# A change to a kernel

A Trainium2 kernel in raw Bass. Each change is traced through the code before it is run; then its result is given, and at the end why.

## The inputs

The reference program's inputs, by name, type and shape:

~~~text
x: float32 [1, 64, 128]
ctx_1024: float32 [1, 6272, 128]
mask_BxSxS2_ff0: float32 [1, 64, 6272]
mask_SxS2_bk1: bool [64, 6272]
L0_xattn_Wq: float32 [128, 128]
L0_xattn_bq: float32 [128]
L0_xattn_Wk: float32 [128, 128]
L0_xattn_bk: float32 [128]
L0_xattn_Wv: float32 [128, 128]
L0_xattn_bv: float32 [128]
L0_xattn_Wo: float32 [128, 128]
L0_xattn_bo: float32 [128]
L0_attn_w_qkv: float32 [128, 384]
L0_attn_w_out: float32 [128, 128]
L0_attn_b_out: float32 [128]
L0_ffn_router_w: float32 [16, 128]
L0_ffn_router_b: float32 [16]
L0_ffn_w1: float32 [512, 128]
L0_ffn_b1: float32 [512]
L0_ffn_w2: float32 [128, 512]
L0_ffn_b2: float32 [128]
L1_xattn_Wq: float32 [128, 128]
L1_xattn_bq: float32 [128]
L1_xattn_Wk: float32 [128, 128]
L1_xattn_bk: float32 [128]
L1_xattn_Wv: float32 [128, 128]
L1_xattn_bv: float32 [128]
L1_xattn_Wo: float32 [128, 128]
L1_xattn_bo: float32 [128]
L1_attn_x_r: float32 [128]
L1_attn_x_w: float32 [128]
L1_attn_x_k: float32 [128]
L1_attn_x_v: float32 [128]
L1_attn_x_a: float32 [128]
L1_attn_x_g: float32 [128]
L1_attn_k_k: float32 [128]
L1_attn_k_a: float32 [128]
L1_attn_r_k: float32 [16, 8]
L1_attn_W_r: float32 [128, 128]
L1_attn_W_k: float32 [128, 128]
L1_attn_W_v: float32 [128, 128]
L1_attn_W_o: float32 [128, 128]
L1_attn_w_lora_a: float32 [128, 64]
L1_attn_w_lora_b: float32 [64, 128]
L1_attn_w_lora_bias: float32 [128]
L1_attn_a_lora_a: float32 [128, 64]
L1_attn_a_lora_b: float32 [64, 128]
L1_attn_a_lora_bias: float32 [128]
L1_attn_g_lora_a: float32 [128, 128]
L1_attn_g_lora_b: float32 [128, 128]
L1_attn_g_lora_bias: float32 [128]
L1_attn_gn_weight: float32 [128]
L1_attn_gn_bias: float32 [128]
L1_ffn_w_gate: float32 [512, 128]
L1_ffn_w_up: float32 [512, 128]
L1_ffn_w_down: float32 [128, 512]
~~~

## The kernel

This version passes the check below. Parts that the changes do not touch are left out, as marked.

~~~python
import numpy as np
import concourse.bass as bass
from concourse import mybir
from contextlib import ExitStack
N, C, T = 64, 128, 6272
H, D = 16, 8
PAIRS = H // 2
TILES = T // 128
BCH, BT = 7, TILES // 7
BW = BT * 128
ACH = 14
# ... lines 12 to 17 stand in the diff
BIG = 1e30
SCALE = float(1.0 / np.sqrt(np.float32(D)))
Q_PART = [0, 1, 2, 0, 1, 0]
K_PART = [0, 0, 0, 1, 1, 2]
QK = len(Q_PART) * 2 * D
QKM = QK + 3
# ... lines 24 to 41 left out
N_CF = _lay([("ident", 128), ("group", 128), ("hmask", 128), ("comb", 18), ("head", H), ("vmask", 128),
             ("cos", N), ("sin", N), ("before", H * H), ("eye8", D)], CF)
CB = {}
N_CB = _lay([("ident", 128), ("rep", 128), ("half", 128), ("spread", 3 * PAIRS * QK)], CB)
def program(nc, x_d, ctx_d, mask0_d, mask1_d, w_d, cols_d, rows_d, cf_d, cb_d, out_d):
    fp32, bf16, u8, i32 = mybir.dt.float32, mybir.dt.bfloat16, mybir.dt.uint8, mybir.dt.int32
    ALU, ACT, AX = mybir.AluOpType, mybir.ActivationFunctionType, mybir.AxisListType
    ctx = ExitStack()
    with ctx:
        def sb(name, shape, dt=fp32):
            return ctx.enter_context(nc.sbuf_tensor(name, shape, dt))
        bank = [ctx.enter_context(nc.psum_tensor(f"bank{i}", [128, 512], fp32)) for i in range(2)]
        wide = [ctx.enter_context(nc.psum_tensor(f"wide{i}", [128, 1024], fp32)) for i in range(2)]
        outb = [ctx.enter_context(nc.psum_tensor(f"outb{i}", [128, 512], fp32)) for i in range(2)]
# ... lines 56 to 58 left out
        cf = sb("cf", [128, N_CF])
        cb = sb("cb", [128, N_CB], bf16)
        ctxT = sb("ctxT", [128, T])
        keys = [sb(f"keys{i}", [128, T], bf16) for i in range(2)]
        mask = sb("mask", [128, T])
        mask_hm = sb("mask_hm", [128, T], bf16)
        mask_lo = sb("mask_lo", [128, T], bf16)
        values = sb("values", [128, TILES, C])
        vpair = [sb(f"vpair{i}", [128, TILES, 32]) for i in range(2)]
        probs = [sb(f"probs{i}", [128, BW]) for i in range(2)]
        kfull = [sb(f"kfull{i}", [128, AW]) for i in range(2)]
        kparts = [sb(f"kparts{i}", [128, 3, AW], bf16) for i in range(2)]
        mrest = [sb(f"mrest{i}", [128, BW]) for i in range(2)]
        qstack = sb("qstack", [128, PAIRS, 128], bf16)
        qparts = sb("qparts", [128, 3, 2, N], bf16)
# ... lines 74 to 77 left out
        mcol = [sb(f"mcol{i}", [128, QKM], bf16) for i in range(2)]
        mres = sb("mres", [128, 2])
        xs = sb("xs", [N, 7, C])
# ... lines 81 to 86 left out
        mhalf = sb("mhalf", [128, N])
# ... lines 88 to 90 left out
        place = {"mask": 0, "ctxT": 0, "values": 0}
        home = {"mask": mask[:, :], "ctxT": ctxT[:, :], "values": values[:, :, :].rearrange("p t c -> p (t c)")}
        def take(where, n, parts=128):
            a = place[where]
            place[where] = a + n
            return home[where][0:parts, a:a + n]
# ... lines 97 to 102 stand in the diff
        qrot = qkrot[:, 0, :]
        kbd = take("mask", H * N)
        prob = take("mask", H * N, N)
        smax = take("mask", H, N)
        probT = take("mask", PAIRS * N).rearrange("p (h n) -> p h n", h=PAIRS)
        v2 = take("mask", C)
# ... lines 109 to 143 left out
        kscr = [nc.dram_tensor(f"key_parts{i}", [3, 128, T], bf16, kind="Internal").ap() for i in range(2)]
        def W(name):
            return w[:, WCOLS[name]]
        def col(name):
            return cols[:, COLS[name]]
        def row(name):
            return rows[:, ROWS[name]]
        def const(name, n=128):
            return cf[0:n, CF[name]]
        def constb(name, n=128):
            return cb[0:n, CB[name]]
        def sem(name):
            return ctx.enter_context(nc.semaphore(name))
        ld_first, ld_rest, ld_mask, ld_bf, ld_mask1, stored = map(sem, (
# ... lines 158 to 168 stand in the diff
        (o_comb, o_norm, o_T, o_Tc, y_proj) = map(sem, ("o_comb", "o_norm", "o_T", "o_Tc", "y_proj"))
        (preset, m_high, m_rest, m_mid, m_parts, m1_ready) = map(sem, (
            "preset", "m_high", "m_rest", "m_mid", "m_parts", "m1_ready"))
        chain = {e: sem(f"{e}_chain") for e in ("dve", "act", "pool")}
        count = {e: 0 for e in chain}
        named = {}
        def once(name):
            if name not in named:
                named[name] = sem(name)
            return named[name]
        def link(which, eng, ins):
            count[which] += 1
            ins.then_inc(chain[which], 1)
            eng.wait_ge(chain[which], count[which])
        def pieces():
# ... lines 184 to 224 stand in the diff
        @block.gpsimd
# ... lines 226 to 239 stand in the diff
                pool.wait_ge(ln_rstd, k + 1)
            def add_bias(k, name):
                pool.wait_ge(x_ready, k)
                if k == 0:
                    pool.wait_ge(ld_first, 64)
# ... lines 245 to 252 stand in the diff
                pool.tensor_tensor(mrest[c % 2][64:128, :], mask[64:128, s], mask_hm[64:128, s],
                                   ALU.subtract).then_inc(m_rest, 1)
                pool.wait_ge(m_mid, c + 1)
                pool.tensor_tensor(mask_lo[64:128, s], mrest[c % 2][64:128, :], mask_hm[64:128, s],
                                   ALU.subtract).then_inc(m_parts, 1)
                pool.wait_ge(m_parts, c + 1)
            def pair_values(L):
# ... lines 260 to 266 stand in the diff
                        vpair[g % 2][:, :, 0:18].rearrange("p t (h e) -> p t h e", e=9)[:, :, :, 0:8],
# ... lines 268 to 280 stand in the diff
            pool.wait_ge(once("kk_sq"), 1)
            pool.tensor_tensor(kk_inv, kk_ss, mhalf[:, :], ALU.pow).then_inc(once("kk_pow"), 1)
            pool.wait_ge(once("kk_pow"), 1)
            pool.wait_ge(once("gn_var"), 1)
            pool.tensor_tensor(gn_rstd, gn_v, mhalf[:, :], ALU.pow).then_inc(once("gn_pow"), 1)
# ... lines 286 to 288 left out
        def _(pe):
            mm = nc.tensor.matmul
            ident = const("ident")
# ... lines 292 to 329 stand in the diff
                if a == 0:
                    pe.wait_ge(k_load[p % 2][0], 96 * (g // 2 + 1))
                if a == CUT // AW:
                    pe.wait_ge(k_load[p % 2][1], 96 * (g // 2 + 1))
                if n >= 2:
                    pe.wait_ge(a_maxed, n - 1)
                mm(bank[a % 2][:, 0:AW], qstack[0:QK, p, :], keys[p % 2][0:QK, a * AW:(a + 1) * AW],
                   start=True, stop=True).then_inc(a_scored, 1)
            def max_rows(L, p):
                g = PAIRS * L + p
                pe.wait_ge(neg_max, g + 1)
                if g >= 2:
# ... lines 342 to 358 stand in the diff
                    if L == 0:
                        mm(u, mask_hm[:, t], constb("rep"), start=False, stop=False)
# ... lines 361 to 367 stand in the diff
                if c == 0:
                    pe.wait_ge(vp_ready, g + 1)
                pe.wait_ge(exped, n + 1)
                for i in range(BT):
                    t = BT * c + i
                    q = 32 * (t % 4)
                    last = mm(outb[p % 2][q:q + 32, 0:128], vpair[p % 2][:, t, :],
                              probs[n % 2][:, 128 * i:128 * i + 128], start=(t < 4), stop=(t >= TILES - 4))
                last.then_inc(pv_done, 1)
            A_PLAN = [3, 3, 3, 3, 2, 0, 0]
            def attention(L):
# ... lines 379 to 401 stand in the diff
                pe.wait_ge(o_saved, PAIRS * (L + 1))
                for h in range(H):
# ... lines 404 to 409 stand in the diff
                nc.tensor.transpose(outb[1][:, 0:N], o[:, :], ident[0:N, 0:N]).then_inc(o_T, 1)
                pe.wait_ge(o_Tc, turn)
# ... lines 412 to 437 stand in the diff
                                           ident[0:N, 0:N])
            last.then_inc(once("self_T"), 1)
            pe.wait_ge(once("self_Tc"), 1)
            for p in range(PAIRS):
                last = mm(bank[1][0:N, 128 + 16 * p:144 + 16 * p], probT[:, p, :], v2[:, 16 * p:16 * p + 16],
# ... lines 443 to 448 stand in the diff
            for f in range(FT):
# ... lines 450 to 455 stand in the diff
                          start=True, stop=True)
            last.then_inc(once("ff_maskT"), 1)
# ... lines 458 to 460 left out
                          start=(f == 0), stop=(f == FT - 1))
            last.then_inc(y_proj, 1)
# ... lines 463 to 468 stand in the diff
            output(1)
            ln_transpose(4)
            pe.wait_ge(once("mixed"), 1)
            for i, name in enumerate(("W_r", "W_k", "W_v")):
                mm(bank[0][:, 64 * i:64 * i + 64], W(name), mix[:, i, :], start=True, stop=True)
            mm(bank[1][0:64, 0:64], W("wla"), mix[:, 3, :], start=True, stop=True)
            mm(bank[1][0:64, 64:128], W("ala"), mix[:, 4, :], start=True, stop=True).then_inc(once("rwkv_proj"), 1)
            pe.wait_ge(once("lora_mid"), 1)
            mm(bank[1][:, 128:192], w[0:64, WCOLS["wlb"]], lmid[:, 0, :], start=True, stop=True)
            mm(bank[1][:, 192:256], w[0:64, WCOLS["alb"]], lmid[:, 1, :], start=True, stop=True).then_inc(once("lora_out"), 1)
            pe.wait_ge(once("rkv_copied"), 1)
            mm(outb[1][:, 0:64], W("gla"), rkv[:, 0, :], start=True, stop=True).then_inc(once("g_mid"), 1)
            pe.wait_ge(once("kk_squared"), 1)
            mm(outb[0][:, 0:64], const("group"), tmpA, start=True, stop=True).then_inc(once("kk_sum"), 1)
            pe.wait_ge(once("g_sig"), 1)
            mm(outb[1][:, 64:128], W("glb"), gsig, start=True, stop=True).then_inc(once("g_out"), 1)
            for i, name in enumerate(("r", "w", "k", "a", "b")):
                pe.wait_ge(once("spread_" + name), 1)
                dst = [wide[0][:, 0:512], wide[0][:, 512:1024], wide[1][:, 0:512], wide[1][:, 512:1024], bank[0][:, 0:512]][i]
                mm(dst, const("group"), diag[:, i, :], start=True, stop=True).then_inc(once("bc_" + name), 1)
            pe.wait_ge(once("rkk"), 1)
            mm(outb[1][:, 128:192], const("group"), tmpB, start=True, stop=True).then_inc(once("bonus_sum"), 1)
# ... lines 491 to 506 left out
            mm(outb[1][:, 192:256], const("group"), oseq, start=True, stop=True).then_inc(once("gn_sum"), 1)
            pe.wait_ge(once("gn_sq"), 1)
            mm(outb[1][:, 256:320], const("group"), tmpA, start=True, stop=True).then_inc(once("gn_sqsum"), 1)
            pe.wait_ge(once("gated"), 1)
            mm(outb[0][0:N, 256:384], gated, W("W_o"), start=True, stop=True).then_inc(y_proj, 1)
# ... lines 512 to 517 stand in the diff
            for f in range(FT):
                last = nc.tensor.transpose(outb[1][:, 64 * f:64 * f + 64], hint[:, 128 * f:128 * f + 128], ident[0:N, 0:N])
            last.then_inc(once("h_intT"), 1)
            pe.wait_ge(once("h_intTc"), 1)
            for f in range(FT):
                last = mm(outb[0][0:N, 256:384], hiT[:, f, :], wq[:, 2, 128 * f:128 * f + 128],
                          start=(f == 0), stop=(f == FT - 1))
            last.then_inc(y_proj, 1)
# ... lines 526 to 548 stand in the diff
                    act.wait_ge(m_parts, c - 1)
                A(mask_hm[:, s], mask[:, s], ACT.Copy).then_inc(m_high, 1)
            def mask_middle(c):
                s = slice(c * BW, (c + 1) * BW)
                act.wait_ge(m_rest, c + 1)
                A(mask_hm[64:128, s], mrest[c % 2][64:128, :], ACT.Copy).then_inc(m_mid, 1)
            def exps(L):
                for n in range(BCH * PAIRS * L, BCH * PAIRS * (L + 1)):
                    act.wait_ge(b_scored, n + 1)
# ... lines 558 to 578 stand in the diff
            act.wait_ge(ld_rest, 32)
            act.wait_ge(x_ready, 1)
# ... lines 581 to 586 stand in the diff
            A(lmid[:, 1, :], bank[1][0:64, 64:128], ACT.Copy).then_inc(once("lora_mid"), 1)
            act.wait_ge(once("lora_out"), 1)
            act.wait_ge(once("neg_bias"), 1)
            for i in range(2):
                last = A(expo[:, i, :], bank[1][:, 128 + 64 * i:192 + 64 * i], ACT.Exp, scale=-1.0, bias=nbias[:, i:i + 1])
            last.then_inc(once("lora_exp"), 1)
            act.wait_ge(once("g_mid"), 1)
            A(gexp, outb[1][:, 0:64], ACT.Exp, scale=-1.0).then_inc(once("g_exp"), 1)
            for i, name in enumerate(("r", "w", "k", "a", "b")):
                act.wait_ge(once("bc_" + name), 1)
                src = [wide[0][:, 0:512], wide[0][:, 512:1024], wide[1][:, 0:512], wide[1][:, 512:1024], bank[0][:, 0:512]][i]
                last = A(along[:, i, :], src, ACT.Copy).then_inc(once("along"), 1)
            for c in range(SEGS - 1):
                act.wait_ge(once("carried"), c + 1)
                A(carryT[:, c, :], bank[c % 2][:, 0:128], ACT.Copy).then_inc(once("carry"), 1)
            act.wait_ge(once("gate_scaled"), 1)
            A(den_, gate_, ACT.Exp, scale=-1.0).then_inc(once("gate_exp"), 1)
        @block.vector
        def _(dve):
            V = nc.vector
            def step(ins):
                link("dve", dve, ins)
            def norm(k, double=False):
# ... lines 610 to 614 left out
                V.tensor_scalar(xn[:, :], x, stat[:, 6:7], stat[:, 9:10], ALU.subtract, ALU.mult).then_inc(ln_norm, 1)
                if k < 5:
                    dve.wait_ge(ln_T, k + 1)
# ... lines 618 to 630 stand in the diff
                step(V.tensor_scalar(qT[:, :], outb[1][:, 0:N], col(f"bq{L}"), SCALE, ALU.add, ALU.mult))
                step(V.tensor_copy(qparts[:, 0, :, :], twice(qT[:, :])))
# ... lines 633 to 641 stand in the diff
                dve.wait_ge(a_scored, n + 1)
                if n >= 2:
                    dve.wait_ge(a_maxed, n - 1)
                m = mask if L == 0 else mask_hm
                V.tensor_tensor_reduce(out=junk[:, a % 2, :], in0=bank[a % 2][:, 0:AW], in1=m[:, a * AW:(a + 1) * AW],
                                       scale=1.0, scalar=-3e38, op0=ALU.add, op1=ALU.max,
                                       accum_out=cmax[p % 2][:, a:a + 1]).then_inc(a_maxed, 1)
            def negate(L, p):
                g = PAIRS * L + p
                mc, mr = mcol[p % 2], mres[:, p % 2:p % 2 + 1]
                dve.wait_ge(a_maxed, ACH * (g + 1))
                step(V.reduce_max(pmax[:, p:p + 1], cmax[p % 2][:, :], AX.X))
                step(V.tensor_scalar(mc[:, QK:QK + 1], pmax[:, p:p + 1], -1.0, None, ALU.mult))
                step(V.scalar_tensor_tensor(out=mr, in0=pmax[:, p:p + 1], scalar=-1.0, in1=mc[:, QK:QK + 1],
                                            op0=ALU.mult, op1=ALU.subtract))
                step(V.tensor_copy(mc[:, QK + 1:QK + 2], mr))
# ... lines 658 to 663 stand in the diff
                V.tensor_copy(outs[:, p, :], outb[p % 2][:, 0:128]).then_inc(o_saved, 1)
# ... lines 665 to 671 stand in the diff
                    for a in range(ACH):
# ... lines 673 to 678 stand in the diff
            def output(L):
                dve.wait_ge(o_comb, L + 1)
                heads = outb[0][0:N, 0:9 * H].rearrange("p (h e) -> p h e", e=9)
                o3 = o[:, :].rearrange("p (h e) -> p h e", e=D)
                step(V.reciprocal(rsum[:, :], heads[:, :, 8]))
                step(V.tensor_tensor(o3, heads[:, :, 0:8], rsum[:, :].unsqueeze(2).broadcast_to([N, H, D]), ALU.mult))
# ... lines 685 to 694 left out
            def residual(k, biased=True):
                dve.wait_ge(y_proj, k)
                if biased:
                    dve.wait_ge(x_res, k)
# ... lines 699 to 714 stand in the diff
            V.tensor_tensor(v2, bank[1][:, 0:128], const("vmask"), ALU.mult)
            V.tensor_tensor(qkrot, proj[:, :, 0, :], turn2("cos"), ALU.mult)
            step(V.tensor_tensor(qksin, proj[:, :, 1, :], turn2("sin"), ALU.mult))
            step(V.tensor_tensor(qkrot, qkrot, qksin, ALU.add))
            V.tensor_tensor(kbd.rearrange("p (h n) -> p h n", h=H), qkrot[:, 1, :].unsqueeze(1).broadcast_to([128, H, N]),
                            const("head").unsqueeze(2).broadcast_to([128, H, N]), ALU.mult).then_inc(once("self_kbd"), 1)
# ... lines 721 to 724 left out
            V.tensor_tensor(p3, s3, smax.unsqueeze(2).broadcast_to([N, H, N]), ALU.subtract).then_inc(once("self_shift"), 1)
# ... lines 726 to 729 left out
            V.tensor_copy(probT, bank[0][:, :].rearrange("p (h n) -> p h n", h=PAIRS)).then_inc(once("self_Tc"), 1)
            dve.wait_ge(once("self_out"), 1)
            V.tensor_tensor(o[:, :].rearrange("p (h e) -> p h e", e=D),
                            bank[1][0:N, 128:256].rearrange("p (h e) -> p h e", e=D),
                            rsum[:, :].unsqueeze(2).broadcast_to([N, H, D]), ALU.mult).then_inc(o_norm, 1)
# ... lines 735 to 744 left out
            step(V.tensor_tensor(even, even, const("before", N), ALU.mult))
            step(V.tensor_tensor(over, over, even, ALU.add))
            step(V.reduce_sum(rank, over3, AX.X))
            V.tensor_scalar(fmask.rearrange("p (i b) -> p i b", i=H), rank.unsqueeze(2).broadcast_to([N, H, INNER // H]),
                            3.5, None, ALU.is_lt).then_inc(once("ff_mask"), 1)
            dve.wait_ge(once("ff_h"), 1)
            step(V.tensor_tensor(hpre.rearrange("p (f n) -> p f n", f=FT),
                                 bank[1][:, 0:256].rearrange("p (f n) -> p f n", f=FT),
                                 col("b1").unsqueeze(2).broadcast_to([128, FT, N]), ALU.add))
# ... lines 754 to 756 left out
            residual(3)
            V.memset(ones, 1.0).then_inc(once("ones"), 1)
# ... lines 759 to 770 stand in the diff
            norm(4)
            x = xnT[:, 0, :]
# ... lines 773 to 775 left out
            step(V.tensor_tensor(delta[:, 1:N], x[:, 0:N - 1], x[:, 1:N], ALU.subtract))
# ... lines 777 to 780 left out
            V.tensor_copy(rkv, bank[0][:, 0:192].rearrange("p (m n) -> p m n", m=3)).then_inc(once("rkv_copied"), 1)
# ... lines 782 to 785 left out
            def spread(i, name, vec):
                V.tensor_tensor(diag[:, i, :].rearrange("p (n j) -> p n j", j=D), vec.unsqueeze(2).broadcast_to([128, N, D]),
                                const("eye8").unsqueeze(1).broadcast_to([128, N, D]), ALU.mult).then_inc(once("spread_" + name), 1)
# ... lines 789 to 805 left out
            V.scalar_tensor_tensor(out=tmpB, in0=r, scalar=col("r_k"), in1=kmix, op0=ALU.mult, op1=ALU.mult).then_inc(once("rkk"), 1)
# ... lines 807 to 818 left out
            before = first
            for s in range(STEPS):
# ... lines 821 to 827 left out
                before = after
# ... lines 829 to 875 left out
            V.tensor_scalar(gate_, bank[0][0:N, :], am[:, 6:7], None, ALU.mult).then_inc(once("gate_scaled"), 1)
# ... lines 877 to 887 left out
            V.scalar_tensor_tensor(out=xs[:, 6, :], in0=outb[0][0:N, 256:384], scalar=am[:, 6:7], in1=xs[:, 5, :],
                                   op0=ALU.mult, op1=ALU.add).then_inc(x_ready, 1)
def constants():
# ... lines 891 to 913 left out
    spread = np.zeros((128, 3, PAIRS, QK), np.float32)
    for j, part in enumerate(Q_PART):
# ... lines 916 to 920 left out
def kernel(**inputs):
# ... lines 922 to 932 left out
    parts = {
# ... lines 934 to 941 left out
    for L in range(2):
# ... lines 943 to 955 left out
    cf, cb = constants()
# ... lines 957 to 971 left out
~~~

## The check

Each version is built for the chip and then run in the instruction-level simulator with its race detector on. The run must end, and the outputs must be finite and agree with the reference within bounds. A version can fail by a data race, a semaphore race, a deadlock, NaN or inf, wrong values, a read of memory that it has not written, or a refusal by the build. The simulator fills memory that was never written with NaN and refuses most reads of bytes that still belong to an earlier tile.

## Change 1, to the kernel above

~~~diff
--- before.py
+++ after.py
@@ -12,6 +12,7 @@
 AW = T // ACH
 CUT = 6 * AW
 VG = (TILES + 3) // 4
+UNITS = ACH + VG
 INNER = 512
 FT = INNER // 128
 STEPS, SEGS = 8, N // 8
@@ -97,6 +98,7 @@
         wq = take("mask", 3 * INNER // 2).bitcast(bf16).rearrange("p (m f) -> p m f", m=3)
         wabs, wmean, winv, ones = take("mask", 3), take("mask", 3), take("mask", 3), take("mask", 128)
         wtmp = take("mask", 2 * INNER).rearrange("p (a f) -> p a f", a=2)
+        more_parts = [take("mask", 3 * AW // 2).bitcast(bf16).rearrange("p (j t) -> p j t", j=3) for _ in range(2)]
         begin = place["mask"]
         qkrot = take("mask", 128).rearrange("p (a n) -> p a n", a=2)
         qksin = take("mask", 128).rearrange("p (a n) -> p a n", a=2)
@@ -158,11 +160,11 @@
             "ld_first", "ld_rest", "ld_mask", "ld_bf", "ld_mask1", "stored"))
         ld_ctx = [sem(f"ld_ctx{i}") for i in range(4)]
         k_load = [[sem(f"k_load{s}_{h}") for h in range(2)] for s in range(2)]
-        k_store = [sem(f"k_store{i}") for i in range(2)]
+        k_store = [sem(f"k_store{i}") for i in range(4)]
         (ln_var, ln_rstd, ln_norm, ln_T, ln_xT, x_res, x_ready) = map(sem, (
             "ln_var", "ln_rstd", "ln_norm", "ln_T", "ln_xT", "x_res", "x_ready"))
-        (q_proj, q_split, q_spread, q_stack, k_projd, k_evac, k_cut, v_projd, v_evac) = map(sem, (
-            "q_proj", "q_split", "q_spread", "q_stack", "k_projd", "k_evac", "k_cut", "v_projd", "v_evac"))
+        (q_proj, q_split, q_spread, q_stack, projd, evac, k_cut) = map(sem, (
+            "q_proj", "q_split", "q_spread", "q_stack", "projd", "evac", "k_cut"))
         (a_scored, a_maxed, neg_max, neg_T, q_full, b_scored, exped, pv_done, vp_ready, o_saved) = map(sem, (
             "a_scored", "a_maxed", "neg_max", "neg_T", "q_full", "b_scored", "exped", "pv_done", "vp_ready",
             "o_saved"))
@@ -184,41 +186,77 @@
             return [(0, 4 * AW), (4 * AW, 8 * AW), (8 * AW, 12 * AW), (12 * AW, T)]
         def ctx_piece(c1):
             return (c1 - 1) // (4 * AW)
+        def units():
+            k, v = 0, 0
+            for u in range(UNITS):
+                if k <= v and k < ACH:
+                    yield "k", k
+                    k += 1
+                else:
+                    yield "v", v
+                    v += 1
+        PLAN = list(units())
+        EARLY = 4
+        def unit_bank(L, u):
+            if L == 0:
+                return wide[u % 4 // 2][:, 512 * (u % 2):512 * (u % 2) + 512]
+            if u < EARLY:
+                return bank[u % 2][:, :]
+            return wide[1][:, 512 * (u % 2):512 * (u % 2) + 512]
+        def key_ring(L, i):
+            if L == 0:
+                return kfull[i % 2][:, :], kparts[i % 2][:, :, :], k_store[i % 2], 16 * (i // 2)
+            r = i % 4
+            full = kfull[r][:, :] if r < 2 else mrest[r - 2][:, 0:AW]
+            parts = kparts[r][:, :, :] if r < 2 else more_parts[r - 2]
+            return full, parts, k_store[r], 16 * (i // 4 + (ACH // 2 if r < 2 else 0))
         block = ctx.enter_context(nc.Block())
         @block.sync
         def _(sp):
+            def load_ctx(i):
+                a, b = pieces()[i]
+                sp.dma_start(ctxT[:, a:b], ctx_d[:, a:b]).then_inc(ld_ctx[i], 16)
+            sp.dma_start(xs[:, 0, :], x_d).then_inc(ld_first, 16)
             sp.dma_start(w[:, 0:W_EARLY], w_d[:, 0:W_EARLY]).then_inc(ld_first, 16)
             sp.dma_start(cols[:, :], cols_d).then_inc(ld_first, 16)
-            for i, (a, b) in enumerate(pieces()):
-                sp.dma_start(ctxT[:, a:b], ctx_d[:, a:b]).then_inc(ld_ctx[i], 16)
-                if i == 0:
-                    sp.dma_start(cf[:, :], cf_d).then_inc(ld_first, 16)
-                    sp.dma_start(xs[:, 0, :], x_d).then_inc(ld_first, 16)
-                    sp.dma_start(cb[:, :], cb_d).then_inc(ld_bf, 16)
+            sp.dma_start(cf[:, :], cf_d).then_inc(ld_first, 16)
+            for i in range(4):
+                load_ctx(i)
+            sp.dma_start(cb[:, :], cb_d).then_inc(ld_bf, 16)
             for half in range(2):
                 sp.dma_start(mask[64 * half:64 * half + 64, :], mask0_d).then_inc(ld_mask, 16)
             sp.dma_start(rows[:, :], rows_d.broadcast_to([N, N_ROWS])).then_inc(ld_rest, 16)
             sp.dma_start(w[:, W_EARLY:W_ALL], w_d[:, W_EARLY:W_ALL]).then_inc(ld_rest, 16)
+            def load_keys(L, p, piece):
+                g = PAIRS * L + p
+                a, b = [(0, CUT), (CUT, T)][piece]
+                if g >= 2:
+                    sp.wait_ge(b_scored, BCH * (g - 2) + (3 if piece == 0 else BCH))
+                for j, part in enumerate(K_PART):
+                    sp.dma_start(keys[g % 2][16 * j:16 * j + 16, a:b],
+                                 kscr[L][part, 16 * p:16 * p + 16, a:b]).then_inc(k_load[g % 2][piece], 16)
             for L in range(2):
                 for i in range(ACH):
+                    _, parts, store, before = key_ring(L, i)
                     sp.wait_ge(k_cut, ACH * L + i + 1)
                     sp.dma_start(kscr[L][:, :, i * AW:(i + 1) * AW].rearrange("j p t -> p j t"),
-                                 kparts[i % 2][:, :, :]).then_inc(k_store[i % 2], 16)
-                for i in range(2):
-                    sp.wait_ge(k_store[i], 16 * (ACH // 2) * (L + 1))
+                                 parts).then_inc(store, 16)
+                    if (i + 1) * AW == CUT and L == 0:
+                        sp.wait_ge(k_store[0], 16 * 3)
+                        sp.wait_ge(k_store[1], 16 * 3)
+                        load_keys(0, 0, 0)
+                for i in range(ACH - 4, ACH):
+                    _, _, store, before = key_ring(L, i)
+                    sp.wait_ge(store, before + 16)
                 if L == 1:
                     sp.wait_ge(x_ready, 1)
                     for half in range(2):
                         sp.dma_start(mask_lo[64 * half:64 * half + 64, 0:T // 2].bitcast(i32),
                                      mask1_d).then_inc(ld_mask1, 16)
                 for p in range(PAIRS):
-                    g = PAIRS * L + p
-                    for piece, (a, b) in enumerate([(0, CUT), (CUT, T)]):
-                        if g >= 2:
-                            sp.wait_ge(b_scored, BCH * (g - 2) + (3 if piece == 0 else BCH))
-                        for j, part in enumerate(K_PART):
-                            sp.dma_start(keys[g % 2][16 * j:16 * j + 16, a:b],
-                                         kscr[L][part, 16 * p:16 * p + 16, a:b]).then_inc(k_load[g % 2][piece], 16)
+                    for piece in range(2):
+                        if (L, p, piece) != (0, 0, 0):
+                            load_keys(L, p, piece)
             sp.wait_ge(x_ready, 6)
             sp.dma_start(out_d, xs[:, 6, :]).then_inc(stored, 16)
             sp.wait_ge(stored, 16)
@@ -226,14 +264,6 @@
         def _(pool):
             def fill(ap, value):
                 link("pool", pool, pool.memset(ap, value))
-            fill(mhalf[:, :], -0.5)
-            for i in range(2):
-                fill(vpair[i][:, :, :], 0.0)
-                fill(mcol[i][:, :], 0.0)
-                fill(keys[i][QK:QKM, :], 1.0)
-                fill(vpair[i][:, :, 0:18].rearrange("p t (h e) -> p t h e", e=9)[:, :, :, 8:9], 1.0)
-            pool.memset(mask_lo[0:64, :], 0.0).then_inc(preset, 1)
-            pool.wait_ge(preset, 1)
             def ln_power(k):
                 pool.wait_ge(ln_var, k + 1)
                 pool.tensor_tensor(stat[:, 9:10], stat[:, 8:9], mhalf[0:N, 0:1], ALU.pow).then_inc(ln_rstd, 1)
@@ -245,8 +275,13 @@
                     pool.wait_ge(ld_rest, 32)
                 pool.tensor_tensor(xb[:, :], xs[:, k, :], row(name), ALU.add).then_inc(x_res, 1)
                 pool.wait_ge(x_res, k + 1)
-            pool.wait_ge(ld_first, 64)
+            fill(mhalf[:, :], -0.5)
             ln_power(0)
+            for i in range(2):
+                heads = vpair[i][:, :, 0:18].rearrange("p t (h e) -> p t h e", e=9)
+                fill(vpair[i][:, :, 18:32], 0.0)
+                fill(heads[:, :, :, 8:9], 1.0)
+                fill(mcol[i][:, :], 0.0)
             for c in range(BCH):
                 s = slice(c * BW, (c + 1) * BW)
                 pool.wait_ge(m_high, c + 1)
@@ -260,7 +295,7 @@
                 for p in range(PAIRS):
                     g = PAIRS * L + p
                     if p == 0:
-                        pool.wait_ge(v_evac, VG * (L + 1))
+                        pool.wait_ge(evac, UNITS * (L + 1))
                     if g >= 2:
                         pool.wait_ge(pv_done, BCH * (g - 1))
                     pool.tensor_copy(
@@ -268,13 +303,26 @@
                         values[:, :, 16 * p:16 * p + 16].rearrange("p t (h e) -> p t h e", e=8)
                     ).then_inc(vp_ready, 1)
                     pool.wait_ge(vp_ready, g + 1)
+            def cut_keys(chunks):
+                for i in chunks:
+                    full, parts, store, before = key_ring(1, i)
+                    pool.wait_ge(evac, UNITS + PLAN.index(("k", i)) + 1)
+                    link("pool", pool, pool.tensor_tensor(full, full, parts[:, 0, :], ALU.subtract))
+                    link("pool", pool, pool.tensor_copy(parts[:, 1, :], full))
+                    pool.tensor_tensor(parts[:, 2, :], full, parts[:, 1, :], ALU.subtract).then_inc(k_cut, 1)
+                    pool.wait_ge(k_cut, ACH + i + 1)
             pair_values(0)
+            cut_keys(range(0, 2))
             add_bias(0, "bo0")
+            cut_keys(range(2, 3))
             ln_power(1)
             add_bias(1, "b_out")
+            cut_keys(range(3, 7))
             ln_power(2)
             add_bias(2, "b2")
+            cut_keys(range(7, 9))
             ln_power(3)
+            cut_keys(range(9, ACH))
             pair_values(1)
             add_bias(3, "bo1")
             ln_power(4)
@@ -292,38 +340,47 @@
             def ln_transpose(k):
                 pe.wait_ge(ln_norm, k + 1)
                 nc.tensor.transpose(outb[0][:, 0:N], xn[:, :], ident[0:N, 0:N]).then_inc(ln_T, 1)
-            def project_keys(L):
-                for i in range(ACH):
-                    if L == 0:
-                        pe.wait_ge(ld_ctx[ctx_piece((i + 1) * AW)], 16)
-                    n = ACH * L + i
-                    if n >= 2:
-                        pe.wait_ge(k_evac, n - 1)
-                    mm(bank[i % 2][:, 0:AW], W(f"Wk{L}"), ctxT[:, i * AW:(i + 1) * AW],
-                       start=True, stop=True).then_inc(k_projd, 1)
-            def project_values(L):
-                for g in range(VG):
-                    n = VG * L + g
-                    if g >= 4:
-                        pe.wait_ge(v_evac, n - 3)
-                    u = wide[g % 4 // 2][:, 512 * (g % 2):512 * (g % 2) + 512]
-                    for t in range(4 * g, min(4 * g + 4, TILES)):
-                        last = mm(u[:, 128 * (t % 4):128 * (t % 4) + 128], ctxT[:, 128 * t:128 * t + 128],
+            def project(L, u):
+                kind, i = PLAN[u]
+                n = UNITS * L + u
+                dst = unit_bank(L, u)
+                if L == 0:
+                    pe.wait_ge(ld_ctx[ctx_piece((i + 1) * AW if kind == "k" else min(T, 512 * (i + 1)))], 16)
+                    if u >= 4:
+                        pe.wait_ge(evac, n - 3)
+                elif u >= 2:
+                    pe.wait_ge(evac, n - 1)
+                if kind == "k":
+                    last = mm(dst[:, 0:AW], W(f"Wk{L}"), ctxT[:, i * AW:(i + 1) * AW], start=True, stop=True)
+                else:
+                    for t in range(4 * i, min(4 * i + 4, TILES)):
+                        last = mm(dst[:, 128 * (t % 4):128 * (t % 4) + 128], ctxT[:, 128 * t:128 * t + 128],
                                   W(f"Wv{L}"), start=True, stop=True)
-                    last.then_inc(v_projd, 1)
+                last.then_inc(projd, 1)
+            upto = [0, 0]
+            def more(L, n):
+                for u in range(upto[L], min(upto[L] + n, UNITS)):
+                    if L == 1 and u == 0:
+                        pe.wait_ge(ld_rest, 32)
+                    if L == 1 and u < 2:
+                        pe.wait_ge(a_maxed, ACH * PAIRS)
+                    if L == 1 and u == EARLY:
+                        pe.wait_ge(exped, BCH * PAIRS)
+                    project(L, u)
+                upto[L] = max(upto[L], min(upto[L] + n, UNITS))
             def queries(L):
                 pe.wait_ge(ln_xT, 1 if L == 0 else 4)
                 mm(outb[1][:, 0:N], W(f"Wq{L}"), xnT[:, 0, :], start=True, stop=True).then_inc(q_proj, 1)
+                more(L, 6 if L == 0 else 2)
                 pe.wait_ge(q_split, L + 1)
                 pe.wait_ge(ld_bf, 16)
-                if L == 1:
-                    pe.wait_ge(v_evac, 2 * VG)
                 spread = constb("spread").rearrange("p (i h r) -> p i h r", i=3, r=QK)
                 for p in range(PAIRS):
                     for i in range(3):
-                        last = mm(wide[0][0:QK, 128 * p:128 * p + 128], spread[:, i, p, :], qparts[:, i, :, :],
+                        last = mm(bank[p // 4][0:QK, 128 * (p % 4):128 * (p % 4) + 128], spread[:, i, p, :], qparts[:, i, :, :],
                                   start=(i == 0), stop=(i == 2))
                 last.then_inc(q_spread, 1)
+                more(L, UNITS if L == 0 else 1)
             def pass_a(L, p, a):
                 g = PAIRS * L + p
                 n = ACH * g + a
@@ -342,17 +399,19 @@
                     pe.wait_ge(o_saved, g - 1)
                 mm(outb[p % 2][0:QKM, 128:256], mcol[p % 2][:, :], constb("ident"),
                    start=True, stop=True).then_inc(neg_T, 1)
-            def pass_b(L, p, c):
+            def pass_b(L, p, c, tiles):
                 g = PAIRS * L + p
                 n = BCH * g + c
-                if c == 0:
-                    pe.wait_ge(q_full, g + 1)
+                if 0 in tiles:
+                    if c == 0:
+                        pe.wait_ge(q_full, g + 1)
+                        if p == 0:
+                            pe.wait_ge(evac, UNITS * (L + 1))
                     if g == 0:
-                        pe.wait_ge(m_parts, BCH)
-                        pe.wait_ge(v_evac, VG)
-                if n >= 2:
-                    pe.wait_ge(exped, n - 1)
-                for i in range(BT):
+                        pe.wait_ge(m_parts, c + 1)
+                    if n >= 2:
+                        pe.wait_ge(exped, n - 1)
+                for i in tiles:
                     t = slice(128 * (BT * c + i), 128 * (BT * c + i) + 128)
                     u = wide[n % 2][:, 128 * i:128 * i + 128]
                     mm(u, keys[p % 2][0:QKM, t], qstack[0:QKM, p, :], start=True, stop=False)
@@ -361,7 +420,8 @@
                         last = mm(u, mask_lo[:, t], constb("rep"), start=False, stop=True)
                     else:
                         last = mm(u, mask_hm[:, t], constb("half"), start=False, stop=True)
-                last.then_inc(b_scored, 1)
+                if BT - 1 in tiles:
+                    last.then_inc(b_scored, 1)
             def weigh(L, p, c):
                 g = PAIRS * L + p
                 n = BCH * g + c
@@ -379,23 +439,33 @@
                 pe.wait_ge(q_stack, L + 1)
                 if L == 1:
                     pe.wait_ge(m1_ready, 1)
+                else:
+                    pe.wait_ge(preset, 1)
                 for a in range(ACH):
                     pass_a(L, 0, a)
+                    if L == 1:
+                        more(1, 1)
                 max_rows(L, 0)
                 for p in range(PAIRS):
-                    a = 0
+                    todo = iter(range(ACH) if p + 1 < PAIRS else ())
+                    def next_a(wanted):
+                        if wanted:
+                            pass_a(L, p + 1, next(todo))
                     for c in range(BCH):
-                        if p + 1 < PAIRS:
-                            for _ in range(A_PLAN[c]):
-                                pass_a(L, p + 1, a)
-                                a += 1
-                        pass_b(L, p, c)
+                        n = A_PLAN[c] if p + 1 < PAIRS else 0
+                        next_a(n > 0)
+                        pass_b(L, p, c, range(0, 4))
+                        next_a(n > 1)
+                        pass_b(L, p, c, range(4, BT))
+                        next_a(n > 2)
                         if c:
                             weigh(L, p, c - 1)
                         elif p:
                             weigh(L, p - 1, BCH - 1)
                         if c == 5 and p + 1 < PAIRS:
                             max_rows(L, p + 1)
+                        if L == 0 and p == PAIRS - 1 and c in (0, 2, 4, 6):
+                            more(1, 1)
                 weigh(L, PAIRS - 1, BCH - 1)
             def output(L):
                 comb = const("comb").rearrange("p (h e) -> p h e", h=2)
@@ -404,6 +474,8 @@
                     last = mm(outb[0][0:N, 9 * h:9 * h + 9], outs[:, h // 2, 64 * (h % 2):64 * (h % 2) + 64],
                               comb[:, h % 2, :], start=True, stop=True)
                 last.then_inc(o_comb, 1)
+                if L == 0:
+                    more(1, 1)
                 project_out(2 * L + 1, f"Wo{L}")
             def project_out(turn, name):
                 pe.wait_ge(o_norm, turn)
@@ -412,26 +484,24 @@
                 mm(outb[0][0:N, 256:384], oT[:, :], W(name), start=True, stop=True).then_inc(y_proj, 1)
             pe.wait_ge(ld_first, 64)
             ln_transpose(0)
-            project_keys(0)
+            more(0, 4)
             queries(0)
-            pe.wait_ge(q_stack, 1)
-            project_values(0)
             attention(0)
             output(0)
-            pe.wait_ge(ld_rest, 32)
+            more(1, 2)
             ln_transpose(1)
-            project_keys(1)
-            project_values(1)
             pe.wait_ge(ln_xT, 2)
-            pe.wait_ge(v_evac, 2 * VG)
+            pe.wait_ge(evac, UNITS + EARLY)
             for i, name in enumerate(("aq", "aqr", "ak", "akr")):
                 mm(bank[0][:, 64 * i:64 * i + 64], W(name), xnT[:, 0, :], start=True, stop=True)
             mm(bank[1][:, 0:128], xnT[:, :, :], W("av"), start=True, stop=True).then_inc(once("self_proj"), 1)
+            more(1, 2)
             pe.wait_ge(once("self_kbd"), 1)
             for i in range(2):
                 last = mm(wide[0][0:N, 512 * i:512 * i + 512], qrot, kbd[:, 512 * i:512 * i + 512],
                           start=True, stop=True)
             last.then_inc(once("self_scored"), 1)
+            more(1, 4)
             pe.wait_ge(once("self_exp"), 1)
             for p in range(PAIRS):
                 last = nc.tensor.transpose(bank[0][:, 64 * p:64 * p + 64], prob[:, 128 * p:128 * p + 128],
@@ -443,6 +513,7 @@
                           start=True, stop=True)
             last.then_inc(once("self_out"), 1)
             project_out(2, "aout")
+            more(1, 2)
             ln_transpose(2)
             pe.wait_ge(ln_xT, 3)
             mm(bank[0][0:N, 0:H], xnT[:, 0, :], W("router"), start=True, stop=True).then_inc(once("routed"), 1)
@@ -450,6 +521,7 @@
                 last = mm(bank[1][:, 64 * f:64 * f + 64], w[:, WCOLS["w1"].start + 128 * f:WCOLS["w1"].start + 128 * f + 128],
                           xnT[:, 0, :], start=True, stop=True)
             last.then_inc(once("ff_h"), 1)
+            more(1, 2)
             pe.wait_ge(once("ff_mask"), 1)
             for f in range(FT):
                 last = mm(outb[1][:, 64 * f:64 * f + 64], fmask[:, 128 * f:128 * f + 128], constb("ident", N)[:, 0:N],
@@ -463,6 +535,7 @@
             pe.wait_ge(once("w_abs"), 1)
             pe.wait_ge(once("ones"), 1)
             mm(outb[1][:, 0:3], ones, wabs, start=True, stop=True).then_inc(once("w_mean"), 1)
+            more(1, 2)
             ln_transpose(3)
             queries(1)
             attention(1)
@@ -512,6 +585,7 @@
             pe.wait_ge(once("x_int"), 1)
             nc.tensor.transpose(outb[0][:, 0:N], xint, ident[0:N, 0:N]).then_inc(once("x_intT"), 1)
             pe.wait_ge(once("x_intTc"), 1)
+            pe.wait_ge(once("ternary"), 3)
             mm(bank[0][0:N, :], xiT, wq[:, 0, :], start=True, stop=True)
             mm(bank[1][0:N, :], xiT, wq[:, 1, :], start=True, stop=True).then_inc(once("gate_up"), 1)
             pe.wait_ge(once("h_int"), 1)
@@ -526,23 +600,25 @@
         @block.scalar
         def _(act):
             A = nc.scalar.activation
-            def evac_keys(L):
-                for i in range(ACH):
-                    n = ACH * L + i
-                    act.wait_ge(k_projd, n + 1)
-                    if n >= 2:
-                        act.wait_ge(k_cut, n - 1)
-                        act.wait_ge(k_store[i % 2], 16 * (n // 2))
-                    A(kfull[i % 2][:, :], bank[i % 2][:, 0:AW], ACT.Identity, bias=col(f"bk{L}"))
-                    A(kparts[i % 2][:, 0, :], bank[i % 2][:, 0:AW], ACT.Identity,
-                      bias=col(f"bk{L}")).then_inc(k_evac, 1)
-            def evac_values(L, g):
-                act.wait_ge(v_projd, VG * L + g + 1)
-                if g == 0 and L == 1:
-                    act.wait_ge(vp_ready, PAIRS)
-                m = min(4, TILES - 4 * g)
-                u = wide[g % 4 // 2][:, 512 * (g % 2):512 * (g % 2) + 128 * m]
-                A(values[:, 4 * g:4 * g + m, :].rearrange("p t c -> p (t c)"), u, ACT.Copy).then_inc(v_evac, 1)
+            def evacuate(L, u):
+                kind, i = PLAN[u]
+                src = unit_bank(L, u)
+                act.wait_ge(projd, UNITS * L + u + 1)
+                if kind == "k":
+                    full, parts, store, before = key_ring(L, i)
+                    depth = 2 if L == 0 else 4
+                    if i >= depth:
+                        act.wait_ge(k_cut, ACH * L + i + 1 - depth)
+                    if before:
+                        act.wait_ge(store, before)
+                    A(full, src[:, 0:AW], ACT.Identity, bias=col(f"bk{L}"))
+                    A(parts[:, 0, :], src[:, 0:AW], ACT.Identity, bias=col(f"bk{L}")).then_inc(evac, 1)
+                else:
+                    if i == 0 and L == 1:
+                        act.wait_ge(vp_ready, PAIRS)
+                    m = min(4, TILES - 4 * i)
+                    A(values[:, 4 * i:4 * i + m, :].rearrange("p t c -> p (t c)"), src[:, 0:128 * m],
+                      ACT.Copy).then_inc(evac, 1)
             def mask_high(c):
                 s = slice(c * BW, (c + 1) * BW)
                 if c >= 2:
@@ -558,21 +634,28 @@
                     if n >= 2:
                         act.wait_ge(pv_done, n - 1)
                     A(probs[n % 2][:, :], wide[n % 2][:, 0:BW], ACT.Exp).then_inc(exped, 1)
+                    late = n - BCH * (PAIRS - 1)
+                    if L == 0 and late in (0, 2, 4, 6):
+                        evacuate(1, late // 2)
             act.wait_ge(ld_first, 64)
-            evac_keys(0)
-            act.wait_ge(ld_mask, 32)
-            for g in range(VG):
-                evac_values(0, g)
-                if g < BCH:
-                    mask_high(g)
-                if 1 <= g <= BCH:
-                    mask_middle(g - 1)
+            m = 0
+            for u in range(UNITS):
+                evacuate(0, u)
+                if u == 7:
+                    act.wait_ge(ld_mask, 32)
+                if u >= 7 and u % 2 and m <= BCH:
+                    if m < BCH:
+                        mask_high(m)
+                    if m:
+                        mask_middle(m - 1)
+                    m += 1
             exps(0)
-            evac_keys(1)
-            for g in range(VG):
-                evac_values(1, g)
+            for u in range(EARLY, 12):
+                evacuate(1, u)
             act.wait_ge(once("self_shift"), 1)
             A(prob, prob, ACT.Exp, scale=SCALE).then_inc(once("self_exp0"), 1)
+            for u in range(12, 17):
+                evacuate(1, u)
             act.wait_ge(ld_mask1, 32)
             act.wait_ge(b_scored, BCH * PAIRS)
             A(mask_hm[:, :], mask_lo[:, 0:T // 2].bitcast(u8), ACT.Copy, scale=-BIG).then_inc(m1_ready, 1)
@@ -581,6 +664,8 @@
             for i, name in enumerate(("gate", "up", "down")):
                 last = A(wq[:, i, :], W(name), ACT.Abs, accum_out=wabs[:, i:i + 1])
             last.then_inc(once("w_abs"), 1)
+            for u in range(17, UNITS):
+                evacuate(1, u)
             exps(1)
             act.wait_ge(once("rwkv_proj"), 1)
             A(lmid[:, 0, :], bank[1][0:64, 0:64], ACT.Tanh)
@@ -618,13 +703,13 @@
                     V.tensor_copy(xnT[:, :, :], outb[0][:, 0:N].unsqueeze(1).broadcast_to([C, 2, N])).then_inc(ln_xT, 1)
                 else:
                     dve.wait_ge(ln_norm, k + 1)
-            def cut_keys(L):
-                for i in range(ACH):
-                    b = i % 2
-                    dve.wait_ge(k_evac, ACH * L + i + 1)
-                    step(V.tensor_tensor(kfull[b][:, :], kfull[b][:, :], kparts[b][:, 0, :], ALU.subtract))
-                    step(V.tensor_copy(kparts[b][:, 1, :], kfull[b][:, :]))
-                    V.tensor_tensor(kparts[b][:, 2, :], kfull[b][:, :], kparts[b][:, 1, :], ALU.subtract).then_inc(k_cut, 1)
+            def cut_keys(chunks):
+                for i in chunks:
+                    full, parts, store, before = key_ring(0, i)
+                    dve.wait_ge(evac, PLAN.index(("k", i)) + 1)
+                    step(V.tensor_tensor(full, full, parts[:, 0, :], ALU.subtract))
+                    step(V.tensor_copy(parts[:, 1, :], full))
+                    V.tensor_tensor(parts[:, 2, :], full, parts[:, 1, :], ALU.subtract).then_inc(k_cut, 1)
             def queries(L):
                 twice = lambda ap: ap.unsqueeze(1).broadcast_to([C, 2, N])
                 dve.wait_ge(q_proj, L + 1)
@@ -633,9 +718,13 @@
                 step(V.tensor_tensor(qres[:, :], qT[:, :], qparts[:, 0, 0, :], ALU.subtract))
                 step(V.tensor_copy(qparts[:, 1, :, :], twice(qres[:, :])))
                 V.tensor_tensor(qparts[:, 2, :, :], twice(qres[:, :]), qparts[:, 1, :, :], ALU.subtract).then_inc(q_split, 1)
+            def stack_queries(L):
                 dve.wait_ge(q_spread, L + 1)
-                V.tensor_tensor(qstack[0:QK, :, :], wide[0][0:QK, :].rearrange("p (h n) -> p h n", n=128),
-                                const("hmask", QK).unsqueeze(1).broadcast_to([QK, PAIRS, 128]), ALU.mult).then_inc(q_stack, 1)
+                for i in range(2):
+                    last = V.tensor_tensor(qstack[0:QK, 4 * i:4 * i + 4, :],
+                                           bank[i][0:QK, :].rearrange("p (h n) -> p h n", n=128),
+                                           const("hmask", QK).unsqueeze(1).broadcast_to([QK, 4, 128]), ALU.mult)
+                last.then_inc(q_stack, 1)
             def maxima(L, p, a):
                 g = PAIRS * L + p
                 n = ACH * g + a
@@ -658,6 +747,11 @@
                 V.tensor_tensor(mc[:, QK + 2:QK + 3], mr, mc[:, QK + 1:QK + 2], ALU.subtract).then_inc(neg_max, 1)
                 dve.wait_ge(neg_T, g + 1)
                 V.tensor_copy(qstack[QK:QKM, p, :], outb[p % 2][QK:QKM, 128:256]).then_inc(q_full, 1)
+            def ternary(i):
+                name = ("gate", "up", "down")[i]
+                V.tensor_scalar(wtmp[:, 0, :], W(name), winv[:, i:i + 1], 0.5, ALU.mult, ALU.is_gt)
+                step(V.tensor_scalar(wtmp[:, 1, :], W(name), winv[:, i:i + 1], -0.5, ALU.mult, ALU.is_lt))
+                V.tensor_tensor(wq[:, i, :], wtmp[:, 0, :], wtmp[:, 1, :], ALU.subtract).then_inc(once("ternary"), 1)
             def save(L, p):
                 g = PAIRS * L + p
                 dve.wait_ge(pv_done, BCH * (g + 1))
@@ -665,7 +759,6 @@
             def attention(L):
                 if L == 0:
                     dve.wait_ge(ld_mask, 32)
-                    dve.wait_ge(preset, 1)
                 else:
                     dve.wait_ge(m1_ready, 1)
                 for p in range(PAIRS):
@@ -673,6 +766,8 @@
                         maxima(L, p, a)
                         if a == 5 and p >= 2:
                             save(L, p - 2)
+                        if L == 1 and a == 8 and 1 <= p <= 3:
+                            ternary(p - 1)
                     negate(L, p)
                 save(L, PAIRS - 2)
                 save(L, PAIRS - 1)
@@ -699,16 +794,21 @@
                 V.tensor_tensor(xs[:, k, :], outb[0][0:N, 256:384], xb[:, :] if biased else xs[:, k - 1, :],
                                 ALU.add).then_inc(x_ready, 1)
                 dve.wait_ge(x_ready, k)
+            pair_of_ones = float(np.array([0x3F803F80], np.uint32).view(np.float32)[0])
+            V.memset(keys[0][QK:QKM, :].bitcast(fp32), pair_of_ones)
             dve.wait_ge(ld_first, 64)
             norm(0)
-            cut_keys(0)
+            V.memset(keys[1][QK:QKM, :].bitcast(fp32), pair_of_ones)
+            V.memset(mask_lo[0:64, :].bitcast(fp32), 0.0).then_inc(preset, 1)
+            cut_keys(range(0, 2))
             queries(0)
-            dve.wait_ge(ld_rest, 32)
+            cut_keys(range(2, 5))
+            stack_queries(0)
+            cut_keys(range(5, ACH))
             attention(0)
             output(0)
             residual(1)
             norm(1)
-            cut_keys(1)
             dve.wait_ge(once("self_proj"), 1)
             proj = bank[0][:, 0:256].rearrange("p (a r n) -> p a r n", a=2, r=2)
             turn2 = lambda name: const(name).unsqueeze(1).broadcast_to([128, 2, N])
@@ -759,12 +859,9 @@
             dve.wait_ge(once("w_mean"), 1)
             step(V.tensor_scalar(wmean, outb[1][:, 0:3], 1.0 / (INNER * C), 1e-5, ALU.mult, ALU.max))
             step(V.reciprocal(winv, wmean))
-            for i, name in enumerate(("gate", "up", "down")):
-                V.tensor_scalar(wtmp[:, 0, :], W(name), winv[:, i:i + 1], 0.5, ALU.mult, ALU.is_gt)
-                step(V.tensor_scalar(wtmp[:, 1, :], W(name), winv[:, i:i + 1], -0.5, ALU.mult, ALU.is_lt))
-                step(V.tensor_tensor(wq[:, i, :], wtmp[:, 0, :], wtmp[:, 1, :], ALU.subtract))
             norm(3)
             queries(1)
+            stack_queries(1)
             attention(1)
             output(1)
             residual(4)
~~~

### Trace

1. The diff, hunk by hunk.
- Constants: `UNITS = ACH + VG`.
- `more_parts`: two regions taken from `mask` before `begin`.
- Semaphores: four `k_store`; `projd` and `evac` replace the separate key and value semaphores.
- Helpers: `PLAN`, `unit_bank`, `key_ring`.
- SP: loads reordered, `load_keys`, an early first key load, store waits by ring.
- Pool: presets shrunk, layer-1 `cut_keys` added.
- PE: `project` and `more` interleave units; query spread moves to `bank`; `pass_b` is split.
- ACT: `evacuate` replaces two helpers, and its calls are scattered between other work.
- DVE: memsets for `keys` and `mask_lo`, `cut_keys` for layer 0 only, `stack_queries`, `ternary` deferred.

2. `PLAN` by hand. ACH = 14, TILES = 49, VG = 13, UNITS = 27. The rule `k <= v` gives u=0 k0, u=1 v0, u=2 k1, and so on: key i at u = 2i, value i at u = 2i+1. The last are u=25 v12 and u=26 k13. Every unit appears once.

3. Space in `mask`. Up to `begin` the shown takes are 768 + 9 + 128 + 1024 + 1344 = 3273 columns. The self-attention takes add 128+128+1024+1024+16+512+128 = 2960, so 6233 of 6272. Lines 109 to 143 are left out, so the other phases' totals cannot be formed, nor can it be seen whether any of their scratch lies in `ctxT`, which layer-1 projection now reads for longer.

4. Early key load. `(i + 1) * AW == CUT` holds at i=5. By then k_store[0] carries chunks 0, 2, 4 and k_store[1] chunks 1, 3, 5, so both waits at 48 cover exactly the stores issued. The `(0, 0, 0)` test skips the second load, so k_load[0][0] still receives 96. Balanced.

5. `key_ring` in layer 1. Slot 0 takes i=0 with `before` = 16·7 = 112, the seven layer-0 stores; i=4 waits 128. Slot 2 takes i=2 with 0 and i=6 with 16. The new full buffer is `mrest[r - 2][:, 0:AW]`, 448 of 896 columns. Is the mask split finished with it? PE has `pe.wait_ge(m_parts, c + 1)` up to c=6 before `b_scored`, and ACT passes all of `exps(0)` before unit 4 (k2). That orders it. `more_parts` overlays `mask`, whose layer-0 reads by DVE precede `neg_max`, `q_full` and `b_scored` by the same path.

6. The removed `dve.wait_ge(preset, 1)`: is DVE's write of `mcol` in `negate` still after Pool's fill? Pool fills with `link` waits, then does the mask chunks. ACT runs `mask_middle(0)` at u=9, which waits `m_rest`; its evac of u=10 (k5) comes later; DVE's cut of k5 waits evac 11. The order is transitive. The memsets of `keys` and `mask_lo` now come from DVE, and PE waits `preset` before `pass_a`. `keys` rows 96 to 98 start at partition 96, and an fp32 view of 6272 bf16 elements is 3136 whole words.

7. `vpair` is no longer zeroed whole. Columns 18:32 are zeroed, column 8 of each head is set to one, and `pair_values` writes columns 0:8 of each nine before `vp_ready`. All 32 columns `weigh` reads are written.

8. PSUM for layer-1 units. u=0 and u=1 use `bank[0]` and `bank[1]` after `a_maxed` 112, when pass A has finished with them. u=2 waits evac 28 and u=3 evac 29. u=4 waits exped 56 before `wide[1]`. Self-attention waits evac 31 before it writes `bank`, and scores into `wide[0]`. No overlap seen in these.

9. ACT's order in layer 1. Units 0 to 3 fall inside `exps(0)`. Then `range(EARLY, 12)`, the self `Exp`, `range(12, 17)`, then `act.wait_ge(ld_mask1, 32)`. Only after that come `m1_ready`, `w_abs` and `for u in range(17, UNITS)`. Can ACT reach u=16? That is k8, needing k_cut 14+8+1-4 = 19, so Pool must have cut key 4. Pool cuts 3 to 6 after `add_bias(1, "b_out")`, which needs x_ready 1; DVE gives that with `residual(1)`. k8 also waits k_store[0] at 16·(2+7) = 144, met when SP stores k0 and k4. PE issues u=15 and u=16 in the `more(1, 2)` before the `ff_mask` wait. So ACT can arrive at the `ld_mask1` wait with evac at 27 + 17 = 44.

10. Who raises `ld_mask1`? The printed SP block issues `mask1_d` under `if L == 1:`, after the whole `for i in range(ACH)` loop and after the `range(ACH - 4, ACH)` waits on the stores. For L=1 the loop's last trip is `sp.wait_ge(k_cut, ACH * L + i + 1)`, that is 28. SP is one instruction stream, so the mask load is not issued before that is met.

11. What does k_cut 28 need? Pool's `cut_keys` waits `evac, UNITS + PLAN.index(("k", i)) + 1`. Key 9 is u=18, so it needs 27 + 18 + 1 = 46. Evac stands at 44 because u=17 and u=18 are evacuated below ACT's `ld_mask1` wait. Cuts 0 to 8 can bring k_cut to at most 14 + 9 = 23. SP's trip i=9 waits for 24 and stays there.

12. Does anything else break the circle? The only printed increments of `ld_mask1` are the two DMAs inside that branch, and the SP and ACT bodies are printed around these points. Before this change, `evac_keys(1)` and all of `evac_values(1, g)` preceded `act.wait_ge(ld_mask1, 32)`, so SP could finish its fourteen stores first. Now ACT waits for SP's mask load, SP waits for Pool's key 9, and Pool waits for ACT's unit 18. PE stops too: its `more(1, 2)` for u=17 and u=18 stands after the wait on `w_abs`, which ACT also issues after the mask wait.

13. Remaining changes, briefly. `ternary` counts one increment per matrix, three in all, and PE waits `ternary` 3. Its reads and writes come in `attention(1)`, after the hang. The `stack_queries` reads of `bank` wait `q_spread`.

14. Weighing. The circle in steps 9 to 12 is met on every schedule, since each link is program order on one engine plus a semaphore count that falls short. The unseen scratch placement of step 3 is only possible. The forecast is a deadlock in the layer-1 projection, ACT at `ld_mask1` and SP at k_cut 24.

Verdict before the run: it deadlocks (chance of passing: 3 in 100).

### Result

The version deadlocked.

~~~text
DeadlockException: Deadlock detected!
simulate(): machine quiescent with 18 timeline(s) still parked — deadlock:
  core 0 I-226: parked on SemWait { wait: SyncWait { sync_type: semaphore, id: 131, ant_name: Some("k_cut"), wait_mode: sem_ge_imm, wait_value: Some(24), wait_reg: None }, receive_overhead_ns: 0 }
  core 0 I-2836: parked on SemWait { wait: SyncWait { sync_type: semaphore, id: 172, ant_name: Some("w_abs"), wait_mode: sem_ge_imm, wait_value: Some(1), wait_reg: None }, receive_overhead_ns: 12 }
  core 0 I-4924: parked on SemWait { wait: SyncWait { sync_type: semaphore, id: 104, ant_name: Some("ld_mask1"), wait_mode: sem_ge_imm, wait_value: Some(32), wait_reg: None }, receive_overhead_ns: 4 }
  core 0 I-515: parked on SemWait { wait: SyncWait { sync_type: semaphore, id: 118, ant_name: Some("ln_var"), wait_mode: sem_ge_imm, wait_value: Some(4), wait_reg: None }, receive_overhead_ns: 35 }
  core 0 I-5808: parked on SemWait { wait: SyncWait { sync_type: semaphore, id: 174, ant_name: Some("w_mean"), wait_mode: sem_ge_imm, wait_value: Some(1), wait_reg: None }, receive_overhead_ns: 7 }
[cut]
~~~

## Trying a fix

Steps 9 to 12 found it: SP at k_cut 24, ACT at ld_mask1 32, PE at w_abs. The mask load must precede the late stores. Layer 1's first pass_a likewise waits for k_load behind all fourteen stores, although PE issues k11 to k13 after it.

~~~diff
--- before.py
+++ after.py
@@ -240,21 +240,22 @@
                     _, parts, store, before = key_ring(L, i)
                     sp.wait_ge(k_cut, ACH * L + i + 1)
+                    if L == 1 and i == 3:
+                        sp.wait_ge(x_ready, 1)
+                        for half in range(2):
+                            sp.dma_start(mask_lo[64 * half:64 * half + 64, 0:T // 2].bitcast(i32),
+                                         mask1_d).then_inc(ld_mask1, 16)
                     sp.dma_start(kscr[L][:, :, i * AW:(i + 1) * AW].rearrange("j p t -> p j t"),
                                  parts).then_inc(store, 16)
-                    if (i + 1) * AW == CUT and L == 0:
-                        sp.wait_ge(k_store[0], 16 * 3)
-                        sp.wait_ge(k_store[1], 16 * 3)
-                        load_keys(0, 0, 0)
+                    if (i + 1) * AW == CUT:
+                        for j in range(i - 3, i + 1):
+                            _, _, store, before = key_ring(L, j)
+                            sp.wait_ge(store, before + 16)
+                        load_keys(L, 0, 0)
                 for i in range(ACH - 4, ACH):
                     _, _, store, before = key_ring(L, i)
                     sp.wait_ge(store, before + 16)
-                if L == 1:
-                    sp.wait_ge(x_ready, 1)
-                    for half in range(2):
-                        sp.dma_start(mask_lo[64 * half:64 * half + 64, 0:T // 2].bitcast(i32),
-                                     mask1_d).then_inc(ld_mask1, 16)
                 for p in range(PAIRS):
                     for piece in range(2):
-                        if (L, p, piece) != (0, 0, 0):
+                        if (p, piece) != (0, 0):
                             load_keys(L, p, piece)
             sp.wait_ge(x_ready, 6)
~~~

Key 3 is cut after x_ready 1, so the mask load no longer needs unit 18. Loading the first key piece after chunk 5 lets pass_a run a=0 to a=4 and issue units 22 to 26 before a=6 needs the rest. Ring waits become 144, 144, 16 and 16, and k_load still gains 96. Left-out scratch in ctxT or a race hidden by the hang remains the main risk. Chance of passing: 72 in 100.

The patched version passed the check.

The run confirms the two edits together; neither was tested alone, and the patched version was not run on a chip. They cure the fault and keep the interleaving; the mask DMAs now stand before the store of k3. "The mask load must precede the late stores" is too strong: `more(L, UNITS)` in `queries(1)`, with `w_abs` and then units 17 to 26 put before ACT's mask wait, would by the code end both circles with the mask load left after the stores (not run).

## Why change 1 failed

Each engine runs its waits in program order, so the first unmet one counts. Pool has cut keys 0 to 8 and then calls `ln_power(3)`, which stands before key 9 and needs ln_var 4 (I-515). DVE raises that in `norm(3)`, behind w_mean (I-5808). PE's w_mean matmul waits for `w_abs`, which ACT raises after its mask wait. That closes the circle; the missing evacuation of unit 18 lies behind it. Moving `w_abs` alone would leave that second link.

By the code a second circle follows, which the deadlock hid and no run showed. PE has issued 22 layer-1 units when the first `pass_a` waits for k_load at 96 · 5 = 480. A load placed after all the stores needs units that PE issues later. Before the change, `project_keys(1)` stood ahead of `attention(1)`.

A chip would hang too: the Trainium skill's page on debugging hangs lists unsatisfiable semaphore waits as a cause.

The trace in hindsight. The forecast was right. Steps 9 to 11 decided it: evac 44, k_cut at most 23, SP waiting for 24, ACT at ld_mask1. The message shows the last two; the two counts come from the code.

Step 12 is false in "Pool waits for ACT's unit 18": Pool is parked at ln_var 4, before `cut_keys(range(9, ACH))`. The same step did see PE held at `w_abs`, without joining Pool to it. Step 14 carries the false link on when it says that the circle in steps 9 to 12 is met. The places named for ACT and SP are right.

The trace did not ask what the first `pass_a` of layer 1 needs; the try did.

Step 3 rested on left-out lines. The patched version leaves the `more_parts` takes as they are and passed the check, so the doubt about scratch in `mask` and `ctxT` did not come true there.

To carry over. When units of work are spread between other waits on an in-order engine, find what each wait left in front of the later units depends on, including a DMA issued behind a loop that needs those same units. Walk every engine to its first unmet wait, not just to the one that closes a circle, and then walk on past the repair to the next wait that the remaining units stand behind.
